# A change to a kernel

A Trainium2 kernel in raw Bass. Each change is traced through the code before it is run; then its result is given, and at the end why.

## The inputs

The reference program's inputs, by name, type and shape:

~~~text
L0_attn_x: float32 [2, 2048, 256]
L0_attn_Wq: float32 [256, 256]
L0_attn_bq: float32 [256]
L0_attn_Wk: float32 [256, 256]
L0_attn_bk: float32 [256]
L0_attn_Wv: float32 [256, 256]
L0_attn_bv: float32 [256]
L0_attn_Wo: float32 [256, 256]
L0_attn_bo: float32 [256]
L0_ffn_gamma_x: float32 [256]
L0_ffn_gamma_slot: float32 [256]
L0_ffn_slot_embeds: float32 [8, 128, 256]
L0_ffn_w1: float32 [256, 1024]
L0_ffn_w2: float32 [1024, 256]
L0_c: float32 [2, 256]
L0_wmod: float32 [256, 1536]
L1_attn_ln_gamma: float32 [256]
L1_attn_ln_beta: float32 [256]
L1_attn_W_in: float32 [256, 1160]
L1_attn_b_in: float32 [1160]
L1_attn_A_log: float32 [8]
L1_attn_D_skip: float32 [8]
L1_attn_dt_bias: float32 [8]
L1_attn_W_out: float32 [512, 256]
L1_attn_b_out: float32 [256]
L1_ffn_gate_w: float32 [16, 256]
L1_ffn_Wg: float32 [16, 512, 256]
L1_ffn_Wu: float32 [16, 512, 256]
L1_ffn_Wd: float32 [16, 256, 512]
L1_ffn_Ws_g: float32 [512, 256]
L1_ffn_Ws_u: float32 [512, 256]
L1_ffn_Ws_d: float32 [256, 512]
L1_c: float32 [2, 256]
L1_wmod: float32 [256, 1536]
~~~

## The kernel

This version passes the check below. Parts that the changes do not touch are left out, as marked.

~~~python
import concourse.bass as bass
from concourse import mybir
from contextlib import ExitStack
F32 = mybir.dt.float32
BF16 = mybir.dt.bfloat16
I32 = mybir.dt.int32
ALU = mybir.AluOpType
FR = mybir.dt.float32r
ACT = mybir.ActivationFunctionType
AX = mybir.AxisListType.X
P = 128
B, T, C = 2, 2048, 256
CH = C // P
NTB = T // P
NT = B * NTB
GT = 4
GW = GT * P
NG = NTB // GT
NMOD = 6
SA, CA, GA, SB, CB, GB = range(NMOD)
# ... lines 21 to 23 left out
E, SL = 8, 128
# ... lines 25 to 42 left out
def exact_matmul(nc, out, ah, al, bh, bl, start, stop):
    nc.tensor.matmul(out, ah, bh, start=start, stop=False)
    nc.tensor.matmul(out, al, bh, start=False, stop=False)
    return nc.tensor.matmul(out, ah, bl, start=False, stop=stop)
# ... lines 47 to 56 left out
def finish_stats(nc, chain, powed, m, n0, n1, eps=LN_EPS):
# ... lines 58 to 60 left out
    def vector():
        dve.tensor_tensor(mean, st[:, :, 1], st[:, :, 4], ALU.add).then_inc(chain, 1)
        dve.tensor_tensor(tmp, st[:, :, 1], st[:, :, 4], ALU.subtract).then_inc(chain, 1)
# ... lines 64 to 74 left out
def attention(nc, m, w):
    scale = float(C) ** -0.5
    with ExitStack() as ctx:
        sb, ps, sem = setup(nc, ctx)
        SLOTS = NG + 1
# ... lines 80 to 95 left out
        RING = 3
# ... lines 97 to 102 left out
        keys0 = nc.alloc_sbuf_tensor_at("o_keys0", [P, CH, SLOTS * GW], F32, offset=kh_at)
        keys1 = nc.alloc_sbuf_tensor_at("o_keys1", [P, CH, SLOTS * GW], F32, offset=kl_at)
        vals0 = nc.alloc_sbuf_tensor_at("o_vals0", [P, SLOTS * GT, C], F32, offset=vh_at)
        vals1 = nc.alloc_sbuf_tensor_at("o_vals1", [P, SLOTS * GT, C], F32, offset=vl_at)
# ... lines 107 to 112 left out
        rows = [vals0[0:B, GT + k, :] for k in range(GT)] + [vals1[0:B, GT + k, :] for k in range(2)]
        cs0 = vals1[:, GT + 2:2 * GT, :].rearrange("p k (b n) -> p k b n", b=B)
        by_two = lambda v: v.rearrange("p (k c) -> p k c", k=CH)
        raw_wvo, wvo = by_two(keys1[:, 0, second_slot]), by_two(keys1[:, 1, second_slot])
        bo, vbb = keys0[:, 0, GW:GW + C], by_two(keys0[:, 0, GW + C:2 * GW])
        kbb, sgn = by_two(keys0[:, 1, GW:GW + C]), keys0[:, 1, GW + C:2 * GW]
        m.area_at, m.seh_at = kh_at, hs_at
        m.seh = nc.alloc_sbuf_tensor_at("o_seh", [P, CH, NS], FR, offset=hs_at)
        m.sel = nc.alloc_sbuf_tensor_at("o_sel", [P, CH, NS], FR, offset=q_at)
        tiles_of = lambda v, k: [v[:, k, i * C:(i + 1) * C] for i in range(2)]
        m.xn = [v[:, i, :] for v in (vals0, vals1) for i in range(GT)] + [t for v in (keys0, keys1) for k in range(CH) for t in tiles_of(v, k)]
        gx, ssx = m.mod[:, 1, GA, :], m.tmp[:, 0:NTB]
        part, top, lifted, nmax = sb("b_part", [P, 2, NG]), sb("b_top", [P, 2]), sb("b_lifted", [P, 2]), sb("b_nmax", [P, 2])
        esum, rden = sb("b_esum", [P, 2]), sb("b_rden", [P, 2])
        pS = ps("b_pS", [P, T])
        pT = ps("b_pT", [P, RING, GW])
        pO = ps("b_pO", [P, C])
        names = ("centred normed weighed summed along rowed s_ready top_done lifted nmax_done exp_done t_ready hi_done lo_done "
                 "pv_done rden_done x_done part_done ones_set shaped c_in slots_in fold_in qk_in silu spread_out fold_ps raw_done small_ps "
                 "small_done gated v_high v_low sgn stats stat_chain powed vrow_sum gated_rows stored opened squared clamped "
# ... lines 133 to 137 left out
        wm_in = [[sem(f"b_wm_in{l}{c}") for c in range(NMOD // 2)] for l in range(2)]
# ... lines 139 to 144 left out
        bank = [n % 2 * (T // 2) if short[n] else 0 for n in range(NT)]
# ... lines 146 to 180 left out
        at = {j: i for i, j in enumerate(jobs)}
# ... lines 182 to 203 left out
        def mod_in(i, src, which):
            part = src[:, which * C:(which + 1) * C]
# ... lines 206 to 212 left out
        def _(sp):
# ... lines 214 to 228 left out
            for k in range(NMOD):
                sp.dma_start(m.mod_dram[1][:, k, :], rows[k]).then_inc(s["stored"], 16)
            sp.wait_ge(s["stored"], 16 * NMOD)
# ... lines 232 to 237 stand in the diff
            nc.gpsimd.memset(m.ident[:], 0.0).then_inc(s["ones_set"], 1)
            nc.gpsimd.memset(m.mask[:], 0.0).then_inc(s["ones_set"], 1)
# ... lines 240 to 251 left out
            def value_row(b):
                pool.wait_ge(s["raw_done"], 3)
# ... lines 254 to 282 left out
            for i, n in enumerate(row_steps):
                some = slice(row_tiles[n][0], row_tiles[n][-1] + 1)
                pool.wait_ge(s["row_clamped"], i + 1)
                nc.gpsimd.tensor_tensor(ssx[:, some], ssx[:, some], m.neghalf[:, some], ALU.pow).then_inc(s["row_powed"], 1)
        @block.tensor
        def _(pe):
# ... lines 289 to 292 left out
            def modulation(job):
# ... lines 294 to 302 left out
                last.then_inc(s["t_ready"], 1)
            def key_in_query(job):
# ... lines 305 to 309 left out
                last.then_inc(s["t_ready"], 1)
# ... lines 311 to 327 left out
            def turn(job):
# ... lines 329 to 335 left out
                last.then_inc(s["t_ready"], 1)
            def turn_embeddings(job):
# ... lines 338 to 342 left out
                last.then_inc(s["t_ready"], 1)
            def query(job):
# ... lines 345 to 350 left out
                last.then_inc(s["t_ready"], 1)
            def value(job):
# ... lines 353 to 360 left out
                last.then_inc(s["t_ready"], 1)
            def scores(n):
# ... lines 363 to 366 left out
                if n == 0:
                    pe.wait_ge(s["raw_done"], 3)
                    pe.wait_ge(s["small_done"], 1)
                    pe.wait_ge(s["shaped"], 2)
                if n >= 2 or n and not alone:
                    pe.wait_ge(s["exp_done"], n - 1 if alone else n)
# ... lines 373 to 392 left out
            def weighted(job):
# ... lines 394 to 398 left out
                for j in range(width(n, g) // P):
                    keys = slice(j * P, (j + 1) * P)
# ... lines 401 to 419 left out
        def _(act):
            def high(job):
                kind, p, o = job
# ... lines 423 to 515 left out
        def _(dve):
# ... lines 517 to 548 left out
            def low(job):
                kind, p, o = job
# ... lines 551 to 600 left out
                nc.vector.tensor_scalar(nmax[:, two], lifted[:, two], along[:, t:t + 1], -scale, ALU.subtract, ALU.mult).then_inc(s["nmax_done"], 1)
# ... lines 602 to 613 left out
            def stats(p):
# ... lines 615 to 621 left out
                nc.vector.tensor_tensor(tmp, st[:, :, 1], st[:, :, 4], ALU.subtract).then_inc(s["stat_chain"], 1)
# ... lines 623 to 629 left out
            def weights_low(b):
                dve.wait_ge(s["v_high"], b + 1)
                nc.vector.tensor_tensor(m.wvol[:, b], wvo, m.wvoh[:, b].bitcast(F32), ALU.subtract).then_inc(s["v_low"], 1)
            def output_weights():
                dve.wait_ge(s["raw_done"], 1)
# ... lines 635 to 648 left out
            def centre(t):
                dve.wait_ge(half_powed, 1)
                nc.vector.scalar_tensor_tensor(out=m.xn[t], in0=m.x[:, t, :], scalar=m.mean[:, t:t + 1], in1=m.mod[:, 0, CB, :],
                                               op0=ALU.subtract, op1=ALU.mult).then_inc(s["row_centred"], 1)
# ... lines 653 to 656 left out
            def clamp(tiles):
                dve.wait_ge(s["row_squared"], tiles[-1] + 1)
                some = ssx[:, tiles[0]:tiles[-1] + 1]
                nc.vector.tensor_scalar(some, some, 1e-24, None, ALU.max).then_inc(s["row_clamped"], 1)
# ... lines 661 to 719 left out
HID = 4 * C
HT = HID // P
# ... lines 722 to 731 left out
def soft_mixture(nc, m, w):
    with ExitStack() as ctx:
        sb, ps, sem = setup(nc, ctx)
        KB = 1024
        placed = lambda name, shape, offset, dt=F32: nc.alloc_sbuf_tensor_at("d_" + name, shape, dt, offset=offset)
        gx, sl, junk = m.mod[:, 1, GA, :], m.mod[:, 0, GA, :], m.mod[:, 0, GA, :]
        eT = [m.mod[:, b, SA:CA + 1, :].rearrange("p k c -> p (k c)") for b in range(2)]
        ES = E // SH
        PW = C + 1
        raw = [sb("d_raw0", [P, T])]
# ... lines 742 to 745 left out
        part = sb("d_part", [P, 2, NG])
        neg = sb("d_neg", [P, HEADS])
        assert nc.sbuf_base <= m.area_at
        area = m.area_at
        xn, seh, sel, top = m.xn, m.seh, m.sel, placed("top", [P, T], m.seT_at)
        xTh, xTl_at = placed("xTh", [P, CH, T], area + 44 * KB, FR), area + 64 * KB
        xTl = placed("xTl", [P, CH, T], xTl_at, FR)
        w1, w2 = placed("w1", [P, CH, HID], xTl_at), placed("w2", [P, HT, C], xTl_at + CH * HID * 4)
        w1l = placed("w1l", [P, CH, HID], xTl_at, FR)
        slots_lows = [placed(f"slots_low{a}", [P, CH, 512], at, FR) for a, at in enumerate((sp0_at, area + 136 * KB))]
        w1h = placed("w1h", [P, CH, HID], area + 44 * KB, FR)
        slots_high = [placed(f"slots_high{a}", [P, CH, 512], area + (52 + 4 * a) * KB, FR) for a in range(SH)]
# ... lines 758 to 766 stand in the diff
        m.winh, m.winl = placed("winh", [P, CH, DT0], kept, FR), placed("winl", [P, CH, DT0], kept + W_BYTES, FR)
        m.cs = placed("cs", [P, NT, 4, HEADS], kept + 2 * W_BYTES)
        m.upto, cumT, m.after, m.ones = [placed(n, [P, P], kept + 22 * KB + k * KB // 2) for k, n in enumerate(("upto", "cumT", "after", "ones"))]
        m.bias, m.u0 = placed("bias", [P, DT0], kept + 24 * KB), placed("u0", [P, B, CH, P], kept + 29 * KB)
        m.etot = placed("etot", [STATE, NT, HEADS], kept + 31 * KB)
        m.wogl, m.wogh = placed("wogl", [P, B, INNER // P, C], kept + 32 * KB, FR), placed("wogh", [P, B, INNER // P, C], kept + 40 * KB, FR)
        assert 2 * W_BYTES + 4 * KB == 22 * KB and DT0 * 4 <= 5 * KB
        first_h, first_l = [placed(n, [P, CH, P], area + k * KB, FR) for k, n in enumerate(("first_h", "first_l"))]
# ... lines 775 to 782 left out
        pT = ps("d_pT", [P, 2, GW])
        pO = ps("d_pO", [P, 2, 512])
# ... lines 785 to 799 left out
        ust = free[:, 40:40 + 24].rearrange("p (a t s) -> p a t s", a=2, t=2)
        umv = free[:, 64:64 + 8].rearrange("p (a t s) -> p a t s", a=2, t=2)
        urs, unb = free[:, 72:76].rearrange("p (a t) -> p a t", a=2), free[:, 76:80].rearrange("p (a t) -> p a t", a=2)
# ... lines 803 to 809 stand in the diff
                 "win_in winh winl wout_in gates_in wog wogh ones_set shaped bias_in bb_in u0_in "
                 "vectors_in f_exp f_u f_chain f_log f_dA f_cum f_sums f_kept f_turned f_cumT f_out").split()
        s = {n: sem("d_" + n) for n in names}
        u_out = [sem(f"d_u_out{k}") for k in range(2)]
        block = ctx.enter_context(nc.Block())
        last_vector, last_gpsimd = finish_stats(nc, s["stat_chain"], s["stat_powed"], m, NTB, NT)
        HALF = T // 2
# ... lines 817 to 824 left out
        def bank(b, et, g):
            return (b * E + et) * NG + g + 1
        turn_at = {q: q + 1 for q in range(PAIRS - 1)}
        dt_at = {q: q + 2 for q in range(PAIRS - 2)}
        seq = []
# ... lines 830 to 841 left out
        at = {k: n for n, k in enumerate(seq)}
# ... lines 843 to 845 left out
        def decay_cols(k):
            a, z, _ = DECAYS[k]
            return slice(0, (z - a) * HEADS)
        def by_head(k, v):
            return v[:, decay_cols(k)].rearrange("p (t h) -> p t h", h=HEADS)
        def decay_tiles(k):
            return slice(*DECAYS[k][:2])
# ... lines 853 to 865 stand in the diff
                sp.dma_start(w2[:], w["w2"].rearrange("(h p) n -> p h n", p=P)).then_inc(s["w_in"], 16)
            def state_mods(b):
                sp.dma_start(umod[b][:], m.mod_dram[1][b, SA:GA + 1, :].partition_broadcast(P)).then_inc(s["mods_in"], 16)
                sp.dma_start(ubout[b][:], w["b_out"].partition_broadcast(P)).then_inc(s["mods_in"], 16)
            def turned_out(b, q):
                await_copy(sp, at[b, "u", q, 0])
                cols = slice((b * NTB + 2 * q) * P, (b * NTB + 2 * q + 2) * P)
# ... lines 873 to 876 left out
                sp.wait_ge(s["tops_in"], 32 * b + 16)
                sp.dma_start(top[:], m.tops_dram.rearrange("t n -> (t n)").partition_broadcast(P)).then_inc(s["tops_in"], 16)
# ... lines 879 to 884 stand in the diff
            sp.dma_start(uwdt, w["W_in"][:, DT0:PROJ].rearrange("(h p) n -> p h n", p=P)).then_inc(s["small_in"], 16)
            sp.dma_start(ugb, w["ln_cols"]).then_inc(s["small_in"], 16)
# ... lines 887 to 896 left out
            sp.wait_ge(s["t_ready"], at[1, "slots", E - 1, 0] + 1)
# ... lines 898 to 908 left out
            sp.dma_start(m.x[:, NTB:NT, :], m.x_dram).then_inc(s["x_back"], 16)
# ... lines 910 to 926 left out
            for q in range(PAIRS):
# ... lines 928 to 932 left out
                if q == 1:
                    sp.wait_ge(u_out[0], 16 * (PAIRS // 2 + 1))
                    for b in range(B):
                        sp.dma_start(m.u0[:, b], m.uT_dram[:, :, b * T:b * T + P]).then_inc(s["u0_in"], 16)
# ... lines 937 to 946 left out
        def _(pool):
# ... lines 948 to 969 left out
            for b in range(B):
# ... lines 971 to 976 left out
                pool.wait_ge(s["h_ready"], (b + 1) * SH * HT)
                for a in range(SH):
                    nc.gpsimd.memset(sp_[a][:].rearrange("p (e c) -> p e c", c=PW)[:, :, C:PW], 1.0).then_inc(s["ones_done"], 1)
            pool.wait_ge(s["sl_ready"], B * E)
# ... lines 981 to 988 left out
            state_rows(1)
        @block.vector
# ... lines 991 to 1002 stand in the diff
                                                   op0=ALU.subtract, op1=ALU.mult).then_inc(s["centred"], 1)
                for k in range(GT):
# ... lines 1005 to 1008 left out
            def first_weights_low(k):
                dve.wait_ge(s["xT_high"], part_no["w1", k])
                nc.vector.tensor_tensor(w1l[:, k], w1[:, k], w1h[:, k].bitcast(F32), ALU.subtract).then_inc(s["xT_low"], 1)
            def slots_low(a):
                dve.wait_ge(s["xT_high"], part_no["slots", a])
                nc.vector.tensor_tensor(slots_lows[a][:], slotsT[a], slots_high[a][:].bitcast(F32), ALU.subtract).then_inc(s["xT_low"], 1)
            def second_weights_low(k):
                js = slice(k * HT // 2, (k + 1) * HT // 2)
                dve.wait_ge(s["xT_high"], part_no["w2", k])
                nc.vector.tensor_tensor(w2l[:, js], w2[:, js], w2h[:, js].bitcast(F32), ALU.subtract).then_inc(s["xT_low"], 1)
            def hidden_low(a, j):
                dve.wait_ge(s["xT_high"], part_no["hid", a * HT + j])
                nc.vector.tensor_tensor(hid_low[:, j], hid[:, j], hid_high[j][:].bitcast(F32), ALU.subtract).then_inc(s["xT_low"], 1)
# ... lines 1022 to 1024 left out
            def rows(b, g):
                dve.wait_ge(s["powed"], g + 1)
                if g == 0:
                    dve.wait_ge(s["sl_ready"], b * E)
                for k in range(GT):
                    nc.vector.scalar_tensor_tensor(out=xn[g * GT + k], in0=hg[:, g % 2, k, :], scalar=ss[:, g % 2, k:k + 1],
                                                   in1=gx, op0=ALU.mult, op1=ALU.mult).then_inc(s["xn_done"], 1)
            def turned_low(b, g):
                n = b * NG + g + 1
                cols = slice(g * GW, (g + 1) * GW)
                dve.wait_ge(s["xT_high"], n + (SPLIT if b else 0))
# ... lines 1036 to 1046 stand in the diff
                nc.vector.tensor_scalar(nmax[:, et % 2:et % 2 + 1], nmax[:, et % 2:et % 2 + 1], -1.0, None,
                                        ALU.mult).then_inc(s["nmax_done"], 1)
            def tops(b, et):
                dve.wait_ge(s["raw_done"], bank(b, et, NG - 1))
                if et > 1:
                    dve.wait_ge(s["top_done"], b * (E - 1) + et - 1)
                nc.vector.tensor_tensor(top[:], raw[0][:] if et == 1 else top[:], raw[et][:], ALU.max).then_inc(s["top_done"], 1)
            def copy_t(b, key):
                n = at[(b,) + key]
                dve.wait_ge(s["t_ready"], n + 1)
                kind, et, g = key
                if kind == "exp":
                    nc.vector.tensor_copy(eT[g % 2], pT[:, n % 2]).then_inc(s["t_copied_d"], 1)
                else:
                    nc.vector.tensor_copy(slotsT[et // ES][:, :, et % ES * P:(et % ES + 1) * P],
                                          pT[:, n % 2, 0:C].rearrange("p (h n) -> p h n", h=CH)).then_inc(s["t_copied_d"], 1)
            def scale_slots(b, et):
                n = b * E + et + 1
                r = rsum[:, et % 2:et % 2 + 1]
                dve.wait_ge(s["exp_done"], n)
                nc.vector.reciprocal(r, esum[:, et % 2:et % 2 + 1]).then_inc(s["rsum_done"], 1)
                dve.wait_ge(s["rsum_done"], n)
                dve.wait_ge(s["sl_ready"], n)
                if et:
                    dve.wait_ge(s["t_ready"], at[b, "slots", et - 1, 0] + 1)
                nc.vector.tensor_scalar(sl, pO[:, et % 2, 0:C], r, None, ALU.mult).then_inc(s["sl_scaled"], 1)
            def row_tops(b, h):
                dve.wait_ge(s["mt_ready"], b * 3 + h + 1)
                nc.vector.tensor_reduce(rmax[:, h * NH:(h + 1) * NH], pT[:].rearrange("p s (t n) -> p (s t) n", n=P), AX, ALU.max).then_inc(s["rmax_done"], 1)
            def keep_tops(b):
                dve.wait_ge(s["mt_ready"], b * 3 + 3)
                nc.vector.tensor_copy(token_tops, pT[0:NTB, 0, 0:P]).then_inc(s["tops_kept"], 1)
            def shift(b, e):
                if e == 0:
                    dve.wait_ge(s["tops_in"], 32 * (b + 1))
                nc.vector.tensor_tensor(raw[e][:], raw[e][:], top[:], ALU.subtract).then_inc(s["shifted"], 1)
            def processed(b, e):
                dve.wait_ge(s["y_ready"], b * E + e + 1)
                nc.vector.tensor_tensor(proc[e][:, 0:C], pO[:, e % 2, 0:C], m.mod[:, b, GB, :], ALU.mult).then_inc(s["y_done"], 1)
            def update(b, t):
# ... lines 1087 to 1089 left out
                nc.vector.reciprocal(r, pO[:, t % 2, C:PW]).then_inc(s["crs_done"], 1)
                dve.wait_ge(s["crs_done"], n)
                nc.vector.scalar_tensor_tensor(out=xt, in0=pO[:, t % 2, 0:C], scalar=r, in1=xt,
                                               op0=ALU.mult, op1=ALU.add).then_inc(s["x_done"], 1)
                dve.wait_ge(s["x_done"], n)
                nc.vector.bn_stats(m.st[:, b * NTB + t, :], xt).then_inc(s["st_done"], 1)
            def row_stats(b, q):
# ... lines 1097 to 1101 left out
                nc.vector.tensor_tensor(tmp, st[:, :, 1], st[:, :, 4], ALU.subtract).then_inc(s["u_chain"], 1)
# ... lines 1103 to 1109 left out
            def state_rows(b, q):
# ... lines 1111 to 1119 left out
                for k in range(2):
                    t = b * NTB + 2 * q + k
                    nc.vector.scalar_tensor_tensor(out=h[:, k], in0=m.x[:, t, :], scalar=m.mean[:, t:t + 1], in1=umod[b][:, CA],
                                                   op0=ALU.subtract, op1=ALU.mult).then_inc(s["u_cent"], 1)
# ... lines 1124 to 1141 left out
            def step_sizes(b, q):
                n = at[b, "dt", q, 0]
                dve.wait_ge(s["t_ready"], n + 1)
                dve.wait_ge(s["u_bias"], 1)
                nc.vector.tensor_tensor(m.dt[:, b * NTB + 2 * q:b * NTB + 2 * q + 2, :], pT[:, n % 2, 0:2 * HEADS].rearrange("p (t h) -> p t h", h=HEADS),
                                        over(ubdt, 2), ALU.add).then_inc(s["t_copied_d"], 1)
            def input_low(k):
                dve.wait_ge(s["winh"], k + 1)
                nc.vector.tensor_tensor(m.winl[:, k], win[k][:], m.winh[:, k].bitcast(F32), ALU.subtract).then_inc(s["winl"], 1)
# ... lines 1151 to 1160 left out
            def first_low():
                dve.wait_ge(s["winh"], CH + 2)
                nc.vector.tensor_tensor(first_l[:], m.u0[:, 0], first_h[:].bitcast(F32), ALU.subtract).then_inc(s["winl"], 1)
# ... lines 1164 to 1208 left out
            def residual(q, part):
# ... lines 1210 to 1214 left out
                if part == 1:
                    dve.wait_ge(s["u_last"], n + 1)
                    nc.vector.tensor_tensor(h, h, over(umod[1][:, GA], 2), ALU.mult).then_inc(s["u_last"], 1)
                if part == 2:
                    dve.wait_ge(s["u_last"], n + 2)
                    nc.vector.tensor_tensor(xq, xq, h, ALU.add).then_inc(s["u_last"], 1)
            for g in range(NG):
# ... lines 1222 to 1227 stand in the diff
                    nc.vector.tensor_tensor(ubdt, ubdt, ubdt2, ALU.add).then_inc(s["u_bias"], 1)
                for et in range(E):
                    if not b and et:
# ... lines 1231 to 1245 stand in the diff
                    scale_slots(b, et)
                    if et:
                        copy_t(b, ("slots", et - 1, 0))
                    if b and et == E - 1:
                        step_sizes(0, et - 2)
                    if et == E - 1:
                        copy_t(b, ("slots", et, 0))
# ... lines 1253 to 1345 left out
        def _(act):
# ... lines 1347 to 1353 left out
            def turned_high(b, g):
                act.wait_ge(s["xT_ready"], b * NG + g + 1)
                nc.scalar.copy(xTh[:, :, g * GW:(g + 1) * GW], staged(b, g)).then_inc(s["xT_high"], 1)
            def first_weights_high(k):
                act.wait_ge(s["w_in"], 32)
                act.wait_ge(s["l_ready"], bank(0, E - 1, NG - 1))
                nc.scalar.copy(w1h[:, k], w1[:, k]).then_inc(s["xT_high"], 1)
            def slots_high_of(a):
                await_copy(act, at[0, "slots", (a + 1) * ES - 1, 0])
# ... lines 1363 to 1369 stand in the diff
                nc.scalar.copy(hid_high[j][:], hid[:, j]).then_inc(s["xT_high"], 1)
            def exps(b, et):
                n = b * E + et + 1
                act.wait_ge(s["nmax_done"], n)
                if n >= 3:
                    act.wait_ge(s["sl_ready"], n - 2)
                nc.scalar.activation(work[:, et % 2], raw[et][:], ACT.Exp, bias=nmax[:, et % 2:et % 2 + 1],
                                     accum_out=esum[:, et % 2:et % 2 + 1]).then_inc(s["exp_done"], 1)
            def keep(b, et, g):
                act.wait_ge(s["l_ready"], bank(b, et, g))
                cols = slice(g * GW, (g + 1) * GW)
                nc.scalar.copy(raw[et][:, cols], pL[:, cols]).then_inc(s["raw_done"], 1)
# ... lines 1382 to 1388 stand in the diff
                    act.wait_ge(s["y_ready"], b * E + a * ES)
                nc.scalar.activation(hid[:, j, :], pL[:, j % 4 * 512:(j % 4 + 1) * 512], ACT.Gelu).then_inc(s["h_done"], 1)
            def weights(b, e):
                act.wait_ge(s["shifted"], b * E + e + 1)
                nc.scalar.activation(raw[e][:], raw[e][:], ACT.Exp).then_inc(s["p_done"], 1)
            def state_normed(b, q):
                n = b * PAIRS + q
                act.wait_ge(s["u_nb"], n + 1)
                if n >= 2:
                    act.wait_ge(s["t_ready"], at[(n - 2) // PAIRS, "u", (n - 2) % PAIRS, 0] + 1)
# ... lines 1399 to 1402 left out
            def state_turned(b, q):
                n, i = b * PAIRS + q, at[b, "u", q, 0]
                act.wait_ge(s["t_ready"], i + 1)
                act.wait_ge(s["small_in"], 64)
                if n >= 2:
                    act.wait_ge(u_out[q % 2], 16 * (n // 2))
                    act.wait_ge(s["t_ready"], at[(n - 2) // PAIRS, "dt", (n - 2) % PAIRS, 0] + 1)
# ... lines 1410 to 1412 left out
                last.then_inc(s["t_copied_a"], 1)
            def input_high():
                for k in range(CH):
                    act.wait_ge(s["win_in"], 32 * CH)
                    act.wait_ge(s["sl_ready"], B * E)
                    nc.scalar.copy(m.winh[:, k], win[k][:]).then_inc(s["winh"], 1)
                act.wait_ge(s["vectors_in"], 16)
                nc.scalar.activation(neg[:], neg[:], ACT.Exp).then_inc(s["winh"], 1)
            def output_high():
                for b in range(B):
                    act.wait_ge(s["wog"], 2 * (b + 1))
                    nc.scalar.copy(m.wogh[:, b], wog[b][:]).then_inc(s["wogh"], 1)
            def first_high():
                act.wait_ge(s["u0_in"], 16 * B)
                nc.scalar.copy(first_h[:], m.u0[:, 0]).then_inc(s["winh"], 1)
# ... lines 1428 to 1445 left out
            for g in range(NG):
                turned_high(0, g)
# ... lines 1448 to 1455 stand in the diff
                            keep(b, et + 1, g)
                    copy_t(b, et, 0)
# ... lines 1458 to 1463 stand in the diff
                        for k in range(CH):
                            first_weights_high(k)
# ... lines 1466 to 1510 left out
                    decay_sums(1)
        @block.tensor
# ... lines 1513 to 1519 stand in the diff
                    pe.wait_ge(s["xT_low"], 1)
                for h in range(CH):
                    for k in range(GT):
                        last = nc.tensor.transpose(staged(b, g)[:, h, k * P:(k + 1) * P], xn[g * GT + k][:, h * P:(h + 1) * P], m.ident[:])
                last.then_inc(s["xT_ready"], 1)
            def logits_of(et, g):
                for k in range(CH):
                    of, cols = slice(et * P, (et + 1) * P), slice(g * GW, (g + 1) * GW)
                    last = exact_matmul(nc, pL[:, cols], seh[:, k, of], sel[:, k, of], xTh[:, k, cols], xTl[:, k, cols], k == 0, k == CH - 1)
                return last
            def logits(b, et, groups):
                for g in groups:
                    pe.wait_ge(s["raw_done"], bank(b, et - 1, g))
                    logits_of(et, g).then_inc(s["l_ready"], 1)
            def transposes(b, key):
                n = at[(b,) + key]
                kind, et, g = key
                if n >= 2:
                    await_copy(pe, n - 2)
                if kind == "exp":
                    for j in range(GT):
                        last = nc.tensor.transpose(pT[:, n % 2, j * P:(j + 1) * P],
                                                   work[:, et % 2, g * GW + j * P:g * GW + (j + 1) * P], m.ident[:])
                else:
                    for h in range(CH):
                        last = nc.tensor.transpose(pT[:, n % 2, h * P:(h + 1) * P], sl[:, h * P:(h + 1) * P], m.ident[:])
# ... lines 1546 to 1554 stand in the diff
                n = b * SH * HT + a * HT + j
                if a or j >= 4:
                    pe.wait_ge(s["h_done"], n - 3)
                dst, of = pL[:, j % 4 * 512:(j % 4 + 1) * 512], slice(j * P, (j + 1) * P)
# ... lines 1559 to 1567 left out
            def outputs(b, et):
                if et >= 2:
                    pe.wait_ge(s["y_done"], b * E + et - 1)
                of = slice(et % ES * P, (et % ES + 1) * P)
                for j in range(HT):
                    if b:
                        last = nc.tensor.matmul(pO[:, et % 2, 0:C], hid[:, j, of], w2[:, j, :], start=j == 0, stop=j == HT - 1)
                    else:
                        if et % ES == 0:
                            pe.wait_ge(s["xT_low"], part_no["hid", et // ES * HT + j])
# ... lines 1578 to 1580 left out
            def turn_tops(b, h):
                if h == 0:
                    await_copy(pe, at[b, "slots", E - 1, 0])
                    pe.wait_ge(s["top_done"], (b + 1) * (E - 1))
# ... lines 1585 to 1589 left out
            def turn_token_tops(b):
                pe.wait_ge(s["rmax_done"], b * 2 + 2)
                nc.tensor.transpose(pT[0:NTB, 0, 0:P], rmax[:], m.ident[:]).then_inc(s["mt_ready"], 1)
            def combine(b, t):
                if t >= 2:
                    pe.wait_ge(s["x_done"], b * NTB + t - 1)
# ... lines 1596 to 1602 left out
            def state_turn(b, q):
# ... lines 1604 to 1609 left out
                last.then_inc(s["t_ready"], 1)
            def state_steps(b, q):
# ... lines 1612 to 1618 left out
                last.then_inc(s["t_ready"], 1)
            def cumulate(k):
                pe.wait_ge(s["f_dA"], k + 1)
                pe.wait_ge(s["shaped"], 2)
                pe.wait_ge(s["h_done"], B * SH * HT)
# ... lines 1624 to 1633 left out
            for b in range(B):
                for g in range(NG):
                    pe.wait_ge(s["xT_low"], b * (NG + SPLIT) + (NG if b and g >= 2 else g + 1))
                    logits_of(0, g).then_inc(s["l_ready"], 1)
                for et in range(E):
# ... lines 1639 to 1642 left out
                    pe.wait_ge(s["exp_done"], b * E + et + 1)
# ... lines 1644 to 1646 left out
                    if b * E + et >= 2:
                        pe.wait_ge(s["sl_scaled"], b * E + et - 1)
                    if b and et < 2:
                        pe.wait_ge(s["x_done"], b * NTB)
# ... lines 1651 to 1654 left out
                    if et:
                        pe.wait_ge(s["sl_scaled"], b * E + et)
# ... lines 1657 to 1663 left out
                pe.wait_ge(s["sl_scaled"], b * E + E)
                transposes(b, ("slots", E - 1, 0))
                turn_tops(b, 0)
                pe.wait_ge(s["raw_done"], bank(b, E - 1, NG - 1))
# ... lines 1668 to 1674 left out
                if b:
                    pe.wait_ge(s["h_done"], b * SH * HT + HT)
# ... lines 1677 to 1686 left out
                if b:
                    pe.wait_ge(s["h_done"], (b + 1) * SH * HT)
# ... lines 1689 to 1726 left out
EX = 16
# ... lines 1728 to 1734 left out
HB = 4
KB = 1024
# ... lines 1737 to 1747 left out
def state_space(nc, m, w):
    with ExitStack() as ctx:
# ... lines 1750 to 1753 left out
        cs, et = m.csb, m.etb
# ... lines 1755 to 1769 left out
        py, pi, pst, pyT = [ps("g_p" + n, [P, 512]) for n in ("y", "i", "st", "yT")]
# ... lines 1771 to 1781 left out
        pT, pg, pS = pi[:, 0:CH * P], py[:, 0:EX], pst[:, 0:P]
# ... lines 1783 to 2032 left out
        def _(dve):
# ... lines 2034 to 2075 left out
                nc.vector.tensor_tensor(xt, xt, po, ALU.add).then_inc(s["x_done"], 1)
# ... lines 2077 to 2084 left out
            def normalise(r):
                row = hx[:, r % HB, 0:C]
# ... lines 2087 to 2367 left out
def shared_and_choice(nc, m, w, out):
    with ExitStack() as ctx:
# ... lines 2370 to 2379 left out
        area = lambda first, n: m.area[:, first * KB // 4:(first + n) * KB // 4]
# ... lines 2381 to 2397 left out
        stored, x_in = m.stored, [sem(f"i_x_in{k}") for k in range(2)]
# ... lines 2399 to 2403 left out
        CHUNKS = 4
        part = lambda t, c: t[:, c * NTB // CHUNKS:(c + 1) * NTB // CHUNKS]
# ... lines 2406 to 2418 left out
        pT = pI[:].rearrange("p q n -> p (q n)").rearrange("p (h t) -> p h t", h=CH)
# ... lines 2420 to 2626 left out
                v.scalar_tensor_tensor(out=tied, in0=rank, scalar=offset[:], in1=tied, op0=ALU.add, op1=ALU.mult).then_inc(s["placed"], 1)
# ... lines 2628 to 2717 left out
def experts(nc, m, w, out):
    with ExitStack() as ctx:
        sb, ps, sem = setup(nc, ctx)
        NTOK = B * CAP // P
# ... lines 2722 to 2724 left out
        pg, pu, po, pT = ps("k_pg", [P, 2, GW]), ps("k_pu", [P, 2, GW]), ps("k_po", [P, NTOK, C]), ps("k_pT", [P, CH, GW])
# ... lines 2726 to 2762 left out
        def _(act):
            def rows_high(i, k):
                act.wait_ge(s["t_ready"], i * 2 + k + 1)
                nc.scalar.copy(xh[:, k], pT[:]).then_inc(s["xh_done"], 1)
# ... lines 2767 to 2800 left out
        def _(dve):
            def rows_low(i, k):
                dve.wait_ge(s["xh_done"], i * 2 + k + 1)
                nc.vector.tensor_tensor(xl[:, k], pT[:], xh[:, k].bitcast(F32), ALU.subtract).then_inc(s["xl_done"], 1)
                if not early(i):
                    dve.wait_ge(s["eo_done"], i * 2 + k - 1)
                nc.vector.tensor_copy(score[:, k], xe[:, k, :, C:ROW]).then_inc(s["score_kept"], 1)
# ... lines 2808 to 2906 left out
def program(nc, a, out):
# ... lines 2908 to 2911 left out
    m.x_dram = nc.dram_tensor("x_dram", [P, NTB, C], F32).ap()
# ... lines 2913 to 2916 left out
    with ExitStack() as ctx:
        sb, ps, sem = setup(nc, ctx)
        m.x = sb("x", [P, NT, C])
        m.x_at = nc.sbuf_base - NT * C * 4
# ... lines 2921 to 2945 left out
        with ExitStack() as scope:
# ... lines 2947 to 2975 left out
            NTOK, WN = B * CAP // P, CH * FE
# ... lines 2977 to 3027 left out
~~~

## The check

Each version is built for the chip and then run in the instruction-level simulator with its race detector on. The run must end, and the outputs must be finite and agree with the reference within bounds. A version can fail by a data race, a semaphore race, a deadlock, NaN or inf, wrong values, a read of memory that it has not written, or a refusal by the build. The simulator fills memory that was never written with NaN and refuses most reads of bytes that still belong to an earlier tile.

## Change 1, to the kernel above

~~~diff
--- before.py
+++ after.py
@@ -232,6 +232,9 @@
             sp.wait_ge(s["gated"], B)
             sp.wait_ge(s["gated_rows"], B)
             sp.dma_start(gx, w["gamma_x"].partition_broadcast(P)).then_inc(s["gx_in"], 16)
+            sp.wait_ge(s["x_done"], NT - NTB // 2)
+            sp.dma_start(m.x_dram[:, NTB // 2:NTB, :], m.x[:, NT - NTB // 2:NT, :]).then_inc(s["stored"], 16)
+            sp.wait_ge(s["stored"], 16 * NMOD + 16)
             sp.wait_ge(s["x_done"], NT)
         @block.gpsimd
         def _(pool):
@@ -758,9 +761,17 @@
         w2l = placed("w2l", [P, HT, C], xTl_at + CH * HID * 4, FR)
         w2h = placed("w2h", [P, HT, C], m.x_at + (NT - HT) * C * 4, FR)
         hid_high = [placed(f"hid_high{j}", [P, 512], area + k * KB, FR) for j, k in enumerate((40, 42, 60, 62, 0, 10, 20, 30))]
+        keys_r = [placed(f"keys{k}r", [P, CH, (NG + 1) * GW], area + 20 * KB * k, FR) for k in range(2)]
+        vals_r = [placed(f"vals{k}r", [P, (NG + 1) * GT, C], area + (40 + 20 * k) * KB, FR) for k in range(2)]
+        low_parts = [v[:, 0:GT, :] for v in vals_r] + [v[:, k, 0:2 * C].rearrange("p (t c) -> p t c", c=C) for v in keys_r for k in range(CH)]
+        part_tiles = [range(0, 4), range(4, 8), range(8, 10), range(10, 12), range(12, 14), range(14, 16)]
+        xn_low = [low_parts[i][:, j, :] for i, some in enumerate(part_tiles) for j in range(len(some))]
+        xn_high = placed("xn_high", [P, NTB, C], m.x_at + NTB * C * 4, FR)
+        high_of = lambda t: (t + NTB // 2) % NTB
+        eTh = [placed(f"eTh{b}", [P, GW], m.x_at + (NT + b * NMOD) * C * 4, FR) for b in range(2)]
         raw += [placed(f"raw{e + 1}", [P, T], area + k * KB) for e, k in enumerate((2, 12, 22, 32, 88, 104, 112))]
         work_at = area + 120 * KB
-        work = placed("work", [P, 2, T], work_at)
+        work, eTl = placed("work", [P, 2, T], work_at), placed("eTl", [P, 2, T], work_at, FR)
         sp_.append(placed("sp1", [P, ES * PW], area + 136 * KB))
         W_BYTES = CH * DT0 * 4
         kept = area + 40 * KB
@@ -803,7 +814,7 @@
         slotsT = [v[:, 0:CH * 512].rearrange("p (k n) -> p k n", k=CH) for v in sp_]
         proc = [v[:, e * PW:(e + 1) * PW] for v in sp_ for e in range(ES)]
         names = ("stat_chain stat_powed centred normed squared clamped powed xn_done xT_ready xT_high xT_low "
-                 "l_ready part_done max_done nmax_done exp_done raw_done top_done t_ready t_copied_a t_copied_d sl_ready rsum_done sl_scaled "
+                 "l_ready part_done max_done nmax_done exp_done raw_done top_done t_ready t_copied_a t_copied_d sl_ready rsum_done sl_scaled e_high "
                  "h_ready h_done y_ready y_done ones_done mt_ready rmax_done tops_kept tops_in shifted p_done o_ready "
                  "crs_done x_done w_in x_out x_back st_done small_in mods_in u_bias u_chain u_pow "
                  "u_cent u_h u_st u_mv u_var u_pow2 u_nb u_un u_add u_gate u_x u_last "
@@ -853,13 +864,14 @@
         def decay_bank(k, j):
             width = (DECAYS[k][1] - DECAYS[k][0]) * HEADS
             return pL[:, k * GW + j * P:k * GW + j * P + width]
-        owner = ["a" if kind == "u" or kind == "exp" and g < 2 else "d" for b, kind, et, g in seq]
+        owner = ["a" if kind == "u" or kind == "exp" and b and g < 2 else "d" for b, kind, et, g in seq]
+        XN_PARTS = len(part_tiles)
         nth = [owner[:n + 1].count(o) for n, o in enumerate(owner)]
         def await_copy(engine, n):
             engine.wait_ge(s["t_copied_" + owner[n]], nth[n])
         @block.sync
         def _(sp):
-            sp.dma_start(m.x_dram, m.x[:, NTB:NT, :]).then_inc(s["x_out"], 16)
+            sp.dma_start(m.x_dram[:, 0:NTB // 2, :], m.x[:, NTB:NTB + NTB // 2, :]).then_inc(s["x_out"], 16)
             def feed_forward(b):
                 sp.wait_ge(s["l_ready"], bank(b, E - 1, NG - 1))
                 sp.dma_start(w1[:], w["w1"].rearrange("(h p) n -> p h n", p=P)).then_inc(s["w_in"], 16)
@@ -879,6 +891,9 @@
             feed_forward(0)
             spread_tops(0)
             sp.wait_ge(s["x_out"], 16)
+            sp.wait_ge(s["sl_ready"], E)
+            sp.dma_start(m.x[:, NTB:NT - HT, :], m.x_dram[:, 0:NTB - HT, :]).then_inc(s["x_out"], 16)
+            sp.wait_ge(s["x_out"], 32)
             sp.wait_ge(s["y_ready"], E)
             sp.dma_start(m.x[:, NT - HT:NT, :], m.x_dram[:, NTB - HT:NTB, :]).then_inc(s["x_out"], 16)
             sp.wait_ge(s["normed"], NTB)
@@ -991,12 +1006,13 @@
         def _(dve):
             def modulate(b, g):
                 if g >= 2:
-                    dve.wait_ge(s["xn_done"], (g - 1) * GT)
+                    dve.wait_ge(s["xn_done"], XN_PARTS + (g - 1) * GT)
                 else:
                     dve.wait_ge(s["y_ready"], b * E)
                     dve.wait_ge(s["stat_powed"], 1)
+                    dve.wait_ge(s["x_out"], 32)
                 if g == NG // 2:
-                    dve.wait_ge(s["x_out"], 32)
+                    dve.wait_ge(s["x_out"], 48)
                 for k in range(GT):
                     t = b * NTB + g * GT + k
                     nc.vector.scalar_tensor_tensor(out=hg[:, g % 2, k, :], in0=m.x[:, t, :], scalar=m.mean[:, t:t + 1], in1=m.mod[:, b, CB, :],
@@ -1036,11 +1052,24 @@
                 if b:
                     dve.wait_ge(s["y_ready"], b * E)
                 nc.vector.tensor_tensor(xTl[:, :, cols], staged(b, g), xTh[:, :, cols].bitcast(F32), ALU.subtract).then_inc(s["xT_low"], 1)
+            def bank_maximum(b, et, g):
+                dve.wait_ge(s["raw_done"], bank(b, et, g))
+                nc.vector.reduce_max(part[:, et % 2, g:g + 1], raw[et][:, g * GW:(g + 1) * GW], axis=AX).then_inc(s["part_done"], 1)
             def maxima(b, et):
+                for g in range(NG):
+                    bank_maximum(b, et, g)
+                row_maximum(b, et)
+            def rows_low(i):
+                dve.wait_ge(s["e_high"], i + 1)
+                dve.wait_ge(s["xT_ready"], part_tiles[i][-1] // GT + 1)
+                a, z = high_of(part_tiles[i][0]), high_of(part_tiles[i][-1]) + 1
+                nc.vector.tensor_tensor(low_parts[i], low_parts[i].bitcast(F32), xn_high[:, a:z].bitcast(F32), ALU.subtract).then_inc(s["xn_done"], 1)
+            def exps_low(et, g):
+                n = at[0, "exp", et, g]
+                dve.wait_ge(s["e_high"], XN_PARTS + et * NG + g + 1)
+                nc.vector.tensor_tensor(eTl[:, et % 2, g * GW:(g + 1) * GW], pT[:, n % 2], eTh[g % 2][:].bitcast(F32), ALU.subtract).then_inc(s["t_copied_d"], 1)
+            def row_maximum(b, et):
                 n = b * E + et + 1
-                for g in range(NG):
-                    dve.wait_ge(s["raw_done"], bank(b, et, g))
-                    nc.vector.reduce_max(part[:, et % 2, g:g + 1], raw[et][:, g * GW:(g + 1) * GW], axis=AX).then_inc(s["part_done"], 1)
                 dve.wait_ge(s["part_done"], n * NG)
                 nc.vector.reduce_max(nmax[:, et % 2:et % 2 + 1], part[:, et % 2], axis=AX).then_inc(s["max_done"], 1)
                 dve.wait_ge(s["max_done"], n)
@@ -1222,6 +1251,8 @@
                 turned_low(0, g)
             for b in range(B):
                 maxima(b, 0)
+                if not b:
+                    rows_low(0)
                 if b:
                     row_stats(0, 0)
                     dve.wait_ge(s["small_in"], 64)
@@ -1231,15 +1262,31 @@
                         tops(b, et)
                     if b and 2 <= et < E - 1:
                         step_sizes(0, et - 2)
-                    if et + 1 < E:
+                    if b and et + 1 < E:
                         maxima(b, et + 1)
                     if b and et:
                         state_offset(0, et - 1)
-                    for g in range(2, NG):
-                        copy_t(b, ("exp", et, g))
-                        if not b and et == E - 1:
-                            first_weights_low(g - 2)
+                    if b:
+                        for g in range(2, NG):
+                            copy_t(b, ("exp", et, g))
+                    else:
+                        if et + 1 < E:
+                            for g in range(NG - 1):
+                                bank_maximum(b, et + 1, g)
+                        if et == 0:
+                            rows_low(1)
+                        exps_low(et, 0)
+                        if et + 1 < E:
+                            bank_maximum(b, et + 1, NG - 1)
+                            row_maximum(b, et + 1)
+                        for g in range(1, NG):
+                            exps_low(et, g)
+                            if et == 0 and g + 1 < NG:
+                                rows_low(2 * g)
+                                rows_low(2 * g + 1)
                     if not b and et == E - 1:
+                        for k in range(CH):
+                            first_weights_low(k)
                         slots_low(0)
                     if b and et == E - 1:
                         tops(b, et)
@@ -1363,7 +1410,7 @@
                 nc.scalar.copy(slots_high[a][:], slotsT[a]).then_inc(s["xT_high"], 1)
             def second_weights_high(k):
                 js = slice(k * HT // 2, (k + 1) * HT // 2)
-                act.wait_ge(s["x_out"], 16)
+                act.wait_ge(s["sl_ready"], E)
                 nc.scalar.copy(w2h[:, js], w2[:, js]).then_inc(s["xT_high"], 1)
             def hidden_high(a, j):
                 act.wait_ge(s["h_done"], a * HT + j + 1)
@@ -1382,7 +1429,15 @@
             def copy_t(b, et, g):
                 n = at[b, "exp", et, g]
                 act.wait_ge(s["t_ready"], n + 1)
-                nc.scalar.copy(eT[g % 2], pT[:, n % 2]).then_inc(s["t_copied_a"], 1)
+                if b:
+                    nc.scalar.copy(eT[g % 2], pT[:, n % 2]).then_inc(s["t_copied_a"], 1)
+                else:
+                    nc.scalar.copy(eTh[g % 2][:], pT[:, n % 2]).then_inc(s["e_high"], 1)
+            def rows_high(i):
+                if i >= 2:
+                    act.wait_ge(s["x_out"], 16)
+                a, z = high_of(part_tiles[i][0]), high_of(part_tiles[i][-1]) + 1
+                nc.scalar.copy(xn_high[:, a:z], low_parts[i].bitcast(F32)).then_inc(s["e_high"], 1)
             def gelu(b, a, j):
                 act.wait_ge(s["h_ready"], b * SH * HT + a * HT + j + 1)
                 if a and j == 0:
@@ -1448,8 +1503,12 @@
             for b in range(B):
                 for g in range(NG):
                     keep(b, 0, g)
+                if not b:
+                    rows_high(0)
                 keep(b, 1, 0)
                 exps(b, 0)
+                if not b:
+                    rows_high(1)
                 for et in range(E):
                     if et + 1 < E:
                         for g in range(0 if et else 1, NG - 1):
@@ -1458,6 +1517,11 @@
                     if et + 1 < E:
                         keep(b, et + 1, NG - 1)
                     copy_t(b, et, 1)
+                    for g in range(NG if b else 2, NG):
+                        if et == 0:
+                            rows_high(2 * g - 2)
+                            rows_high(2 * g - 1)
+                        copy_t(b, et, g)
                     if et + 1 < E:
                         exps(b, et + 1)
                     elif not b:
@@ -1513,7 +1577,7 @@
         def _(pe):
             def turn(b, g):
                 if b:
-                    pe.wait_ge(s["xn_done"], (g + 1) * GT)
+                    pe.wait_ge(s["xn_done"], XN_PARTS + (g + 1) * GT)
                     if g >= 2:
                         pe.wait_ge(s["xT_low"], NG + SPLIT + g - 1)
                 elif g == NG - 1:
@@ -1546,9 +1610,16 @@
                 last.then_inc(s["t_ready"], 1)
             def slots(b, et, g):
                 await_copy(pe, at[b, "exp", et, g])
+                if not b and et == 0:
+                    pe.wait_ge(s["xn_done"], (1, 2, 4, 6)[g])
                 for j in range(GT):
-                    last = nc.tensor.matmul(pO[:, et % 2, 0:C], eT[g % 2][:, j * P:(j + 1) * P], xn[g * GT + j],
-                                            start=g == 0 and j == 0, stop=g == NG - 1 and j == GT - 1)
+                    t, of = g * GT + j, slice(j * P, (j + 1) * P)
+                    begin, end = t == 0, t == NTB - 1
+                    if b:
+                        last = nc.tensor.matmul(pO[:, et % 2, 0:C], eT[g % 2][:, of], xn[t], start=begin, stop=end)
+                    else:
+                        last = exact_matmul(nc, pO[:, et % 2, 0:C], eTh[g % 2][:, of], eTl[:, et % 2, t * P:(t + 1) * P],
+                                            xn_high[:, high_of(t)], xn_low[t], begin, end)
                 if g == NG - 1:
                     last.then_inc(s["sl_ready"], 1)
             def hidden(b, a, j):
~~~

### Trace

1. Hunks in order.
- Attention SP: after `x_done` 24, stores `m.x[:, 24:32]` to `x_dram[:, 8:16]` and waits for `stored` 112.
- Soft-mixture placements: `keys_r`, `vals_r`, `low_parts`, `xn_low` (FR views over area 0..80 KB), `xn_high` at `x_at` + 16 KB, `eTh` 2 KB each behind `m.x`, `eTl` over `work`.
- Names: semaphore `e_high`.
- `owner`: all batch 0 exp copies become "d"; `XN_PARTS` = 6; the first `x_dram` store is halved.
- SP: an extra reload of tiles 16..23, with `x_out` going 16, 32, 48.
- DVE: `modulate` counts; `bank_maximum`, `row_maximum`, `rows_low`, `exps_low`; reordered main loop.
- ACT: `second_weights_high` waits on `sl_ready`; `copy_t` splits by batch; `rows_high`; loop order.
- PE: `turn` count; `slots` of batch 0 uses `exact_matmul`.

2. Attention store. NT - NTB // 2 = 24, and the store reads tiles 24..31. Are they final at count 24? The order of attention jobs is in left-out lines, so this stays undecided. The wait of 16 * 6 + 16 = 112 matches six stores plus this one. The first half, `m.x[:, 16:24]`, is stored in the next block with `x_out` 16.

3. Placements. One key buffer is 2 * 5 * 512 * 4 = 20480 bytes, 20 KB, and one value buffer is 5 * 4 * 256 * 4 = 20 KB. `low_parts` 0 and 1 are four tiles at 40 and 60 KB; parts 2..5 are two tiles at 0, 10, 20 and 30 KB. `m.xn` lists vals0, vals1, keys0 k=0, keys0 k=1, keys1 k=0, keys1 k=1, which matches tiles 0..3, 4..7, 8..9, 10..11, 12..13, 14..15, provided the attention offsets step by 20 KB (left out). `raw` starts at 2 KB, just past the 2 KB of tiles 8 and 9, and `xTh` at 44 KB, past tiles 0..3. Nothing collides. `eTh` assumes that `m.mod` follows `m.x`; that allocation is left out.

4. `xn_high`. `high_of(0)` = 8 and `high_of(3)` = 11, so part 0 goes to 8:12, shape [P, 4, C], equal to `low_parts[0]`. Part 2 goes to 0:2, part 5 to 6:8. Indices 8..15 are tiles 24..31, stored by the attention block; indices 0..7 are tiles 16..23, and `rows_high(i)` for i >= 2 waits for `x_out` 16. That closes the overwrite. `w2h` covers tiles 24..31 and its writer now waits for `sl_ready` E, after the last batch 0 read of `xn_high`.

5. `x_out` chain. SP waits 16, issues the reload of 16..23, waits 32, waits `y_ready` E, issues the reload of 24..31. Only one transfer is in flight on the semaphore, so 32 and 48 are unambiguous. `modulate` g < 2 needs 32, and g = 2 needs 48. Closed.

6. `eTl` over `work`. `exps_low(et, g)` writes columns that PE transposed before `t_ready` for that group. `exps` of n >= 3 waits for `sl_ready` n - 2, so slot n - 2 has finished with `eTl` of the same parity. Closed. In `rows_low`, xT_ready is 1, 2, 3, 3, 4, 4 for parts 0..5, so the in-place subtraction follows the transposes of those tiles.

7. `e_high` on ACT, batch 0, et = 0. Only ACT increments it. Program order from the diff and the lines beside it:
- `rows_high(0)` after `keep(0, 0, g)`: 1.
- `rows_high(1)` after `exps(b, 0)`: 2.
- `copy_t(b, et, 0)`: 3.
- `copy_t(b, et, 1)`: 4.
- loop g = 2: `rows_high(2)`, `rows_high(3)`: 5, 6; `copy_t(b, et, 2)`: 7.
- loop g = 3: `rows_high(4)`, `rows_high(5)`: 8, 9; `copy_t(b, et, 3)`: 10.

8. What does DVE wait for? `exps_low(et, g)` waits for `XN_PARTS + et * NG + g + 1`. For (0, 0) that is 6 + 0 + 0 + 1 = 7. The true value after `copy_t(0, 0, 0)` is 3. The formula counts all six `rows_high` before the first copy, but four of them are issued later. Value 7 arrives only when `copy_t(0, 0, 2)` completes. Is that merely late, or impossible?

9. Follow the chain. `copy_t(0, 0, 2)` on ACT does `act.wait_ge(s["t_ready"], n + 1)` with n = `at[0, "exp", 0, 2]`. The construction of `seq` is left out, but groups 0 and 1 of et = 0 come ahead of group 2 on the two-slot `pT`, so n is at least 2. With the order exp 0, 1, 2 it is n = 2, and ACT needs `t_ready` 3. PE `transposes` for n >= 2 does `await_copy(pe, n - 2)`, here entry 0.

10. `owner[0]` was "a" for g < 2; the new expression `kind == "exp" and b and g < 2` gives "d" when b = 0. So `nth[0]` = 1 and PE waits for `t_copied_d` >= 1. Batch 0's first increment of `t_copied_d` is at the end of `exps_low(0, 0)`: `copy_t` for slots comes after `scale_slots`, later in the DVE program. `copy_t` on ACT for b = 0 now increments `e_high`, not `t_copied_a`, so it supplies nothing either.

11. The cycle: DVE `exps_low(0, 0)` waits for `e_high` 7; `e_high` stands at 6 until ACT `copy_t(0, 0, 2)` runs; that copy waits for `t_ready` of group 2; PE waits for `t_copied_d` 1; that comes only from `exps_low(0, 0)`. Could another path lift `e_high` to 7? `rows_high(4)` would, but it stands behind `copy_t(0, 0, 2)` on ACT, whose queue is strict FIFO by the Trainium skill's page on the tensor engine. No other engine increments `e_high`. The cycle is closed on every schedule.

12. Does DVE reach that wait? Before it stand `rows_low(0)` (e_high 1), `bank_maximum(0, 1, 0..2)` (from `keep`) and `rows_low(1)` (e_high 2, xT_ready 2), all satisfiable. If anything earlier stalled, the result would still be a stall.

13. Same counting slip in `rows_low`: `rows_low(2)` waits for 3 while `rows_high(2)` makes 5. Alone this would allow an in-place subtraction before the high part exists, but DVE order puts it behind `exps_low(0, 1)`, which waits for 8, so it is never reached.

14. Remaining places. From et = 1 on, the formula is right: 6 + 4 + 0 + 1 = 11 follows the total of 10. `xn_done` of batch 1 adds 6 for the six `rows_low`, matching `XN_PARTS`. The PE waits (1, 2, 4, 6) cover tiles up to 3, 7, 11, 15. `exps_low` and its later `eTh` overwrite are ordered through `t_copied_d` and `t_ready`.

15. Weighing: the certain fault is the `e_high` count at et = 0, which makes DVE, ACT and PE wait on each other early in the soft mixture. The undecided item is the tile order of step 2, which no printed line shows to be wrong. The forecast is a deadlock.

Verdict before the run: it deadlocks (chance of passing: 4 in 100).

### Result

The version read memory that it had not written, or went out of bounds.

~~~text
RuntimeError: Attempt to read data for sbuf tensor d_vals0r_4987 (id: 93) accessed memory that's potentially conflicting with
  - o_vals0_51 (line 105, 
~~~

## Trying a fix

The message, cut after "line 105,", names a read through `d_vals0r` of bytes last written through `o_vals0`, the tensor of line 105. The change places `vals_r[0]` over them, and `rows_high(0)` reads `low_parts[0]` through it before any write through that tensor. `rows_low` reads the alias likewise, and `keys_r` and `vals_r[1]` have the same slip. Step 3 compared addresses only. The repair must read through attention's tensors and keep the FR views for the subtraction's output, as `first_weights_low` does with `w1` and `w1l`; replacing the FR views would lose the matmul dtype. `m.xn_parts` supplies whole parts. Steps 8 to 13 found a second fault, now hidden: `e_high` reaches 1, 2, 5, 6, 8, 9 for row parts and 3, 4, 7, 10 for the first copies. Both waits need those counts.

~~~diff
--- before.py
+++ after.py
@@ -122,4 +122,5 @@
         tiles_of = lambda v, k: [v[:, k, i * C:(i + 1) * C] for i in range(2)]
         m.xn = [v[:, i, :] for v in (vals0, vals1) for i in range(GT)] + [t for v in (keys0, keys1) for k in range(CH) for t in tiles_of(v, k)]
+        m.xn_parts = [v[:, 0:GT, :] for v in (vals0, vals1)] + [v[:, k, 0:2 * C].rearrange("p (t c) -> p t c", c=C) for v in (keys0, keys1) for k in range(CH)]
         gx, ssx = m.mod[:, 1, GA, :], m.tmp[:, 0:NTB]
         part, top, lifted, nmax = sb("b_part", [P, 2, NG]), sb("b_top", [P, 2]), sb("b_lifted", [P, 2]), sb("b_nmax", [P, 2])
@@ -1061,11 +1062,11 @@
                 row_maximum(b, et)
             def rows_low(i):
-                dve.wait_ge(s["e_high"], i + 1)
+                dve.wait_ge(s["e_high"], (1, 2, 5, 6, 8, 9)[i])
                 dve.wait_ge(s["xT_ready"], part_tiles[i][-1] // GT + 1)
                 a, z = high_of(part_tiles[i][0]), high_of(part_tiles[i][-1]) + 1
-                nc.vector.tensor_tensor(low_parts[i], low_parts[i].bitcast(F32), xn_high[:, a:z].bitcast(F32), ALU.subtract).then_inc(s["xn_done"], 1)
+                nc.vector.tensor_tensor(low_parts[i], m.xn_parts[i], xn_high[:, a:z].bitcast(F32), ALU.subtract).then_inc(s["xn_done"], 1)
             def exps_low(et, g):
                 n = at[0, "exp", et, g]
-                dve.wait_ge(s["e_high"], XN_PARTS + et * NG + g + 1)
+                dve.wait_ge(s["e_high"], XN_PARTS + et * NG + g + 1 if et else (3, 4, 7, 10)[g])
                 nc.vector.tensor_tensor(eTl[:, et % 2, g * GW:(g + 1) * GW], pT[:, n % 2], eTh[g % 2][:].bitcast(F32), ALU.subtract).then_inc(s["t_copied_d"], 1)
             def row_maximum(b, et):
@@ -1438,5 +1439,5 @@
                     act.wait_ge(s["x_out"], 16)
                 a, z = high_of(part_tiles[i][0]), high_of(part_tiles[i][-1]) + 1
-                nc.scalar.copy(xn_high[:, a:z], low_parts[i].bitcast(F32)).then_inc(s["e_high"], 1)
+                nc.scalar.copy(xn_high[:, a:z], m.xn_parts[i]).then_inc(s["e_high"], 1)
             def gelu(b, a, j):
                 act.wait_ge(s["h_ready"], b * SH * HT + a * HT + j + 1)
~~~

Each part is read through the tensor that wrote it and becomes FR only at the output of `rows_low`, so later matmul reads find written bytes. The new `e_high` counts follow the printed ACT order and open the cycle of step 11, with no added semaphore or space. The risk lies in the left-out `seq` and PE order, now that all batch 0 exp copies count on `t_copied_d`, and in reuse of `eTh`. A pass is somewhat likelier than not. Chance of passing: 66 in 100.

The patched version passed the check.

The pass confirms that reads through `m.xn_parts` satisfy the check and that the `e_high` counts end the run (not run on a chip). It cures the refused read for the check only; the bytes read stay the same. The counts open a separate cycle, which was traced with `seq` left out. No run tested the reads or the counts alone. `rows_low` and `exps_low` wait for the copies they use, so no printed overlap is given up. The forecast's doubt over `seq` rested on left-out lines.

## Why change 1 failed

The deciding rule comes from the check: most reads of bytes still owned by an earlier tensor are refused under another name before a write under that name. Before the change, `turn` and `slots` read these rows as `xn[...]`, the names that had written them. This refused read alone would not harm a chip.

The second fault has its own rule: a wait on a shared count must ask for at least the place of the needed increment in the producer's program order, and for no place that can be reached only after the waiter goes on. No run showed that cycle alone, because the refused read came first.

On a chip. Only the checker objects to this; by the code and the pages no harm to the result on a chip follows (not run).

The trace in hindsight. Step 3 is where the trace went wrong. It matched `low_parts` to `m.xn` tile by tile and closed with "Nothing collides", without asking under which name the bytes were last written. The printed code answered: `m.xn` is built from `vals0` and its companions, `vals_r` holds fresh `placed(...)` tensors, and the first use of `low_parts` is as a source.

Step 12 repeated the omission: it called `rows_low(0)` satisfiable with `e_high` 1, although `rows_high(0)`, which makes that 1, holds the refused read. Step 15 therefore ranked the deadlock first.

Steps 7 and 8 hold, and the patched version waits for the counts that step 7 lists. "Every schedule" in step 11 rests partly on `seq`, which is left out.

To carry over. When a change lays a new tensor over bytes that an earlier tensor filled, find the first read through the new name and require a write of those bytes under that name before it, or keep that read under the old name; matching addresses do not satisfy this checker. Do this before ranking a later deadlock first.
